# A change to a kernel

A Trainium2 kernel in raw Bass. Each change is traced through the code before it is run; then its result is given, and at the end why.

## The inputs

The reference program's inputs, by name, type and shape:

~~~text
r_dense_features: float32 [512, 128]
ids: int32 [512, 26]
tbl_0: float32 [1000, 128]
tbl_1: float32 [1000, 128]
tbl_2: float32 [125000, 128]
tbl_3: float32 [1000, 128]
tbl_4: float32 [12500, 128]
tbl_5: float32 [12500, 128]
tbl_6: float32 [1000, 128]
tbl_7: float32 [1250, 128]
tbl_8: float32 [1000, 128]
tbl_9: float32 [12500, 128]
tbl_10: float32 [12500, 128]
tbl_11: float32 [1000, 128]
tbl_12: float32 [1000, 128]
tbl_13: float32 [1250, 128]
tbl_14: float32 [1000, 128]
tbl_15: float32 [1000, 128]
tbl_16: float32 [1000, 128]
tbl_17: float32 [12500, 128]
tbl_18: float32 [1000, 128]
tbl_19: float32 [12500, 128]
tbl_20: float32 [1000, 128]
tbl_21: float32 [1250, 128]
tbl_22: float32 [1250, 128]
tbl_23: float32 [1250, 128]
tbl_24: float32 [12500, 128]
tbl_25: float32 [1250, 128]
W_top1: float32 [607, 512]
b_top1: float32 [512]
W_top2: float32 [512, 256]
b_top2: float32 [256]
W_top3: float32 [256, 1]
~~~

## The kernel

This version passes the check below.

~~~python
from contextlib import ExitStack
import numpy as np
import concourse.bass as bass
from concourse import mybir
P = 128
QUAD = 32
BATCH, DIM, SPARSE = 512, 128, 26
FEATS = SPARSE + 1
TILES = BATCH // P
HID1, HID2 = 512, 256
N1, N2 = HID1 // P, HID2 // P
BANK = 512
LAST = TILES - 1
ONEHOT_TABLES = (0, 1, 3, 6, 8, 11, 12, 14, 15, 16)
ONEHOTS = len(ONEHOT_TABLES)
ROWS = 1000
RCHUNKS = 8
PADDED = P * RCHUNKS
RAW_BUFS = 3
ROW_BUFS = 3
SPLIT_BUFS = 3
IDS_BUFS = 2
DVE_CHUNKS = 6
SLOTS = 32
DENSE_SLOT = 2
PAIR_SLOTS = ((4, 7), (9, 10), (0, 1), (3, 5), (6, 8))
COPIED = (2, 4, 7, 9, 10)
FIRST_GATHERED = 1 + ONEHOTS
GROUP = 4
GROUPS = [range(p, p + GROUP) for p in range(FIRST_GATHERED, FEATS, GROUP)]
FIELD_AT = {DENSE_SLOT: 0}
FIELD_AT.update(zip([slot for pair in PAIR_SLOTS for slot in pair], [1 + n for n in ONEHOT_TABLES]))
FIELD_AT.update(zip(range(FIRST_GATHERED, FEATS), [1 + n for n in range(SPARSE) if n not in ONEHOT_TABLES]))
ZCHUNKS = 4
CUT = (3, 9, 16, 22)
ABOVE = ((0, 6, 7, 13), (3, 5, 8, 10), (11, 12, 15, 16), (14, 17, 18, 21))
BELOW = ((13, 19, 20, 26), (22, 23, 24, 25), (0, 1, 3, 4), (5, 6, 8, 9))
ZCOPIES = 2 * len(CUT)
AFTER_LOOKUP = [[(0, 0)], [(0, 1)], [(0, 2)], [(0, 3)], [], [(1, 0)], [(1, 1)], [(1, 2)], [(1, 3)], [(2, 0)]]
def quads(cols):
    a, b, c, d = cols
    if a + d == b + c:
        return a, c - a, b - a
    raise ValueError(cols)
def tower(nc, dense, ids, oh_ids, tables, w_inter, w_dense, b1, w2, b2, w3, out):
    fp32, fp32r, i32 = mybir.dt.float32, mybir.dt.float32r, mybir.dt.int32
    ALU, ACT = mybir.AluOpType, mybir.ActivationFunctionType
    with ExitStack() as ctx:
        def sb(name, shape, dt=fp32):
            return ctx.enter_context(nc.sbuf_tensor(name, shape, dt))
        def pb(name, cols):
            return ctx.enter_context(nc.psum_tensor(name, [P, cols], fp32))
        def sem(name):
            return ctx.enter_context(nc.semaphore(name))
        ids_sb = sb("ids_sb", [P, TILES * SPARSE], i32)
        oh_ids_rows = sb("oh_ids_rows", [ONEHOTS, BATCH], i32)
        oh_ids_r = sb("oh_ids_r", [ONEHOTS, BATCH], fp32r)
        row_pick = sb("row_pick", [ONEHOTS, ONEHOTS, P], fp32r)
        rowno_i = sb("rowno_i", [P, RCHUNKS], i32)
        rowno = sb("rowno", [P, RCHUNKS])
        minus_rowno = sb("minus_rowno", [P, RCHUNKS])
        ids_all = sb("ids_all", [P, IDS_BUFS, BATCH], i32)
        table_sb = sb("table_sb", [P, RAW_BUFS, RCHUNKS * DIM])
        table_hi = sb("table_hi", [P, SPLIT_BUFS, RCHUNKS * DIM], fp32r)
        table_lo = sb("table_lo", [P, SPLIT_BUFS, RCHUNKS * DIM], fp32r)
        onehot = sb("onehot", [P, 2, RCHUNKS, BATCH], fp32r)
        dense_sb = sb("dense_sb", [P, TILES, DIM])
        gathered = sb("gathered", [P, ROW_BUFS, FEATS - FIRST_GATHERED, DIM])
        featT = sb("featT", [P, BATCH, SLOTS])
        denseT = sb("denseT", [P, BATCH])
        zT = sb("zT", [P, ZCHUNKS, BATCH])
        w_inter_sb = sb("w_inter_sb", [P, ZCHUNKS, HID1])
        w_dense_sb = sb("w_dense_sb", [P, 2, HID1])
        w2_sb = sb("w2_sb", [P, N1, HID2])
        w3_sb = sb("w3_sb", [P, N2])
        b1_sb = sb("b1_sb", [P, N1])
        b2_sb = sb("b2_sb", [P, N2])
        h1 = sb("h1", [P, N1, P])
        h2 = sb("h2", [P, N2, P])
        y_sb = sb("y_sb", [1, BATCH])
        ident = sb("ident", [P, P])
        fill_ps = [pb(f"fill_ps{i}", BANK) for i in range(2)]
        gram_ps = [pb(f"gram_ps{i}", 2 * BANK) for i in range(2)]
        h1_ps = pb("h1_ps", BANK)
        h2_ps = pb("h2_ps", BANK)
        ids_in = sem("ids_in")
        dense_in = sem("dense_in")
        table_in = [sem(f"table_in{k}") for k in range(ONEHOTS)]
        oh_rows_in = sem("oh_rows_in")
        ids_all_in = [sem(f"ids_all_in{i}") for i in range(IDS_BUFS)]
        oh_rows_ready = sem("oh_rows_ready")
        row_pick_ready = sem("row_pick_ready")
        rowno_int = sem("rowno_int")
        minus_ready = sem("minus_ready")
        rowno_ready = sem("rowno_ready")
        hi_ready = sem("hi_ready")
        lo_ready = sem("lo_ready")
        ids_for_dve = sem("ids_for_dve")
        onehot_dve = sem("onehot_dve")
        onehot_act = sem("onehot_act")
        id_off_ready = sem("id_off_ready")
        onehot_used = sem("onehot_used")
        lookup_read = sem("lookup_read")
        copied = sem("copied")
        w_inter_in = sem("w_inter_in")
        w_dense_in = sem("w_dense_in")
        w2_in = sem("w2_in")
        small_in = sem("small_in")
        rows_in = [[sem(f"rows_in{t}_{g}") for g in range(len(GROUPS))] for t in range(TILES)]
        ident_zero = sem("ident_zero")
        ident_ready = sem("ident_ready")
        dsum_ready = sem("dsum_ready")
        denseT_ready = sem("denseT_ready")
        filled = [sem(f"filled{i}") for i in range(2)]
        fill_read = [sem(f"fill_read{i}") for i in range(2)]
        gram_ready = sem("gram_ready")
        z_dve = sem("z_dve")
        z_act = sem("z_act")
        h1_psum = sem("h1_psum")
        h1_psum_last = sem("h1_psum_last")
        h1_ready = sem("h1_ready")
        h1_act = sem("h1_act")
        h2_psum = sem("h2_psum")
        h2_ready = sem("h2_ready")
        y_psum = sem("y_psum")
        y_ready = sem("y_ready")
        out_done = sem("out_done")
        block = ctx.enter_context(nc.Block())
        def fill_no(t, g):
            return 1 + t * len(GROUPS) + g
        def dve_reads(t, g):
            return fill_no(t, g) % 2 == 0
        def fills_of_bank(bank, upto):
            return (upto - bank + 1) // 2
        def transposed(n):
            return n // 2 + 1
        def ids_ps(k):
            return (h1_ps, h2_ps)[k % 2][:, :]
        def lookup_ps(k):
            return gram_ps[k // 2 % 2][:, k % 2 * BANK:k % 2 * BANK + BATCH]
        def lookup_pair(pair):
            return gram_ps[pair % 2][:, :].rearrange("d (f b) -> d b f", f=2)
        def pair_target(pair, slots):
            return featT[:, :, slots[0]:slots[1] + 1:slots[1] - slots[0]]
        def group_source(bank, g):
            return fill_ps[bank][:, :].rearrange("d (f b) -> d b f", f=GROUP)
        def group_target(t, g):
            first = GROUPS[g][0]
            return featT[:, t * P:(t + 1) * P, first:first + GROUP]
        def z_source(t, j, cols, rows):
            first, outer, inner = quads(cols)
            at = gram_ps[t % 2][QUAD * j:QUAD * j + rows, first:first + 1]
            return bass.AP(tensor=at.tensor, offset=at.offset,
                           ap=[at.ap[0], [outer, 2], [inner, 2], [SLOTS, QUAD]])
        def z_target(t, j, q, rows):
            b0 = t * P + j * QUAD
            return zT[QUAD * q:QUAD * q + rows, :, b0:b0 + QUAD].rearrange("i (c e) s -> i c e s", c=2)
        def layer1_ps(t, n):
            if t == LAST and n >= N1 // 2:
                return gram_ps[(LAST + 1) % 2][:, (n - N1 // 2) * P:(n - N1 // 2 + 1) * P]
            return h1_ps[:, n * P:(n + 1) * P]
        @block.sync
        def _(sp):
            def load_table(k):
                if k >= RAW_BUFS:
                    sp.wait_ge(hi_ready, k - RAW_BUFS + 1)
                    sp.wait_ge(lo_ready, k - RAW_BUFS + 1)
                rows = tables[ONEHOT_TABLES[k]].rearrange("(p c) d -> p (c d)", c=RCHUNKS)
                sp.dma_start(table_sb[:, k % RAW_BUFS, :], rows).then_inc(table_in[k], 16)
            def spread_ids(k):
                if k >= IDS_BUFS:
                    sp.wait_ge(id_off_ready, (RCHUNKS - DVE_CHUNKS) * (k - IDS_BUFS + 1))
                sp.dma_start(ids_all[:, k % IDS_BUFS, :], oh_ids[k].partition_broadcast(P)) \
                    .then_inc(ids_all_in[k % IDS_BUFS], 16)
            sp.dma_start(ids_sb[:, :], ids).then_inc(ids_in, 16)
            load_table(0)
            spread_ids(0)
            load_table(1)
            spread_ids(1)
            sp.dma_start(dense_sb[:, :, :], dense.rearrange("(t p) d -> p t d", p=P)).then_inc(dense_in, 16)
            for k in range(2, ONEHOTS):
                load_table(k)
                spread_ids(k)
                if k == 5:
                    sp.dma_start(w_dense_sb[:, :, :], w_dense).then_inc(w_dense_in, 16)
                    sp.dma_start(w3_sb[:, :], w3).then_inc(small_in, 16)
                    sp.dma_start(b1_sb[:, :], b1).then_inc(small_in, 16)
                    sp.dma_start(b2_sb[:, :], b2).then_inc(small_in, 16)
            sp.dma_start(w_inter_sb[:, :, :], w_inter).then_inc(w_inter_in, 16)
            sp.dma_start(w2_sb[:, :, :], w2.rearrange("(k p) n -> p k n", p=P)).then_inc(w2_in, 16)
            sp.wait_ge(y_ready, TILES)
            sp.dma_start(out.rearrange("b a -> a b"), y_sb[:, :]).then_inc(out_done, 16)
            sp.wait_ge(out_done, 16)
        @block.gpsimd
        def _(pool):
            pool.memset(ident[:, :], 0.0).then_inc(ident_zero, 1)
            pool.iota(rowno_i[:, :], pattern=[[1, RCHUNKS]], base=0, channel_multiplier=RCHUNKS) \
                .then_inc(rowno_int, 1)
            pool.wait_ge(ident_zero, 1)
            pool.affine_select(out=ident[:, :], in_=ident[:, :], compare_op=ALU.not_equal, fill=1.0,
                               base=0, pattern=[[-1, P]], channel_multiplier=1).then_inc(ident_ready, 1)
            pool.wait_ge(ids_in, 16)
            for t in range(TILES):
                if t >= ROW_BUFS:
                    for bank in range(2):
                        pool.wait_ge(filled[bank], fills_of_bank(bank, fill_no(t - ROW_BUFS, len(GROUPS) - 1) + 1))
                for g, group in enumerate(GROUPS):
                    for pos in group:
                        table = FIELD_AT[pos] - 1
                        col = t * SPARSE + table
                        pool.indirect_dma_start(
                            out=gathered[:, t % ROW_BUFS, pos - FIRST_GATHERED, :], out_offset=None, in_=tables[table],
                            in_offset=bass.IndirectOffsetOnAxis(ap=ids_sb[:, col:col + 1], axis=0),
                        ).then_inc(rows_in[t][g], 16)
        @block.scalar
        def _(act):
            act.dma_start(oh_ids_rows[:, :], oh_ids).then_inc(oh_rows_in, 16)
            def pair_to_featT(pair):
                act.wait_ge(onehot_used, RCHUNKS * 2 * (pair + 1))
                if PAIR_SLOTS[pair][0] in COPIED:
                    copy = FEATS + COPIED.index(PAIR_SLOTS[pair][0])
                    nc.scalar.activation(pair_target(pair, (copy, copy + 1)), lookup_pair(pair), ACT.Copy) \
                        .then_inc(copied, 1)
                nc.scalar.activation(pair_target(pair, PAIR_SLOTS[pair]), lookup_pair(pair), ACT.Copy) \
                    .then_inc(lookup_read, 2)
            def fill_to_featT(t, g):
                n = fill_no(t, g)
                if not dve_reads(t, g):
                    act.wait_ge(filled[n % 2], transposed(n))
                    nc.scalar.activation(group_target(t, g), group_source(n % 2, g), ACT.Copy) \
                        .then_inc(fill_read[n % 2], 1)
            def products_to_zT(t, half):
                j = 2 + half
                act.wait_ge(gram_ready, t + 1)
                for q in range(4):
                    nc.scalar.activation(z_target(t, j, q, QUAD), z_source(t, j, BELOW[q], QUAD), ACT.Copy) \
                        .then_inc(z_act, 1)
                for q in range(4):
                    act.wait_ge(z_act, ZCOPIES * (2 * t + half) + q + 1)
                    nc.scalar.activation(z_target(t, j, q, CUT[q]), z_source(t, j, ABOVE[q], CUT[q]), ACT.Copy) \
                        .then_inc(z_act, 1)
            def hidden1_last_half():
                act.wait_ge(h1_psum_last, 1)
                for n in range(N1 // 2, N1):
                    nc.scalar.activation(h1[:, n, :], layer1_ps(LAST, n), ACT.Relu, bias=b1_sb[:, n:n + 1]) \
                        .then_inc(h1_act, 1)
            def hidden2(t):
                act.wait_ge(h2_psum, t + 1)
                for n in range(N2):
                    nc.scalar.activation(h2[:, n, :], h2_ps[:, n * P:(n + 1) * P], ACT.Relu,
                                         bias=b2_sb[:, n:n + 1]).then_inc(h2_ready, 1)
            def high_parts(k):
                act.wait_ge(table_in[k], 16)
                if k >= SPLIT_BUFS:
                    act.wait_ge(onehot_used, RCHUNKS * (k - SPLIT_BUFS + 1))
                nc.scalar.activation(table_hi[:, k % SPLIT_BUFS, :], table_sb[:, k % RAW_BUFS, :], ACT.Copy).then_inc(hi_ready, 1)
            act.wait_ge(rowno_int, 1)
            nc.scalar.activation(minus_rowno[:, :], rowno_i[:, :], ACT.Copy, scale=-1.0).then_inc(minus_ready, 1)
            act.wait_ge(oh_rows_in, 16)
            nc.scalar.activation(oh_ids_r[:, :], oh_ids_rows[:, :], ACT.Copy).then_inc(oh_rows_ready, 1)
            high_parts(0)
            act.wait_ge(minus_ready, 1)
            for k in range(ONEHOTS):
                act.wait_ge(ids_all_in[k % IDS_BUFS], 16 * (k // IDS_BUFS + 1))
                if k >= 2:
                    act.wait_ge(onehot_used, RCHUNKS * (k - 1))
                for c in range(DVE_CHUNKS, RCHUNKS):
                    nc.scalar.activation(onehot[:, k % 2, c, :], ids_all[:, k % IDS_BUFS, :], ACT.Abs,
                                         bias=minus_rowno[:, c:c + 1]).then_inc(id_off_ready, 1)
                act.wait_ge(id_off_ready, (RCHUNKS - DVE_CHUNKS) * (k + 1))
                nc.scalar.activation(onehot[:, k % 2, DVE_CHUNKS:, :], onehot[:, k % 2, DVE_CHUNKS:, :].bitcast(fp32), ACT.Relu,
                                     bias=1.0, scale=-1.0).then_inc(onehot_act, RCHUNKS - DVE_CHUNKS)
                if k + 1 < ONEHOTS:
                    high_parts(k + 1)
                if k == 1:
                    act.wait_ge(filled[0], 1)
                    nc.scalar.activation(denseT[:, :], fill_ps[0][:, :], ACT.Copy).then_inc(denseT_ready, 1)
                    nc.scalar.activation(featT[:, :, FEATS], fill_ps[0][:, :], ACT.Copy).then_inc(copied, 1)
                    nc.scalar.activation(featT[:, :, DENSE_SLOT], fill_ps[0][:, :], ACT.Copy).then_inc(fill_read[0], 1)
                if k >= 2 and k % 2 == 0:
                    pair_to_featT(k // 2 - 1)
                if k >= 1:
                    for t, g in AFTER_LOOKUP[k - 1]:
                        fill_to_featT(t, g)
            pair_to_featT(ONEHOTS // 2 - 1)
            for t, g in AFTER_LOOKUP[ONEHOTS - 1]:
                fill_to_featT(t, g)
            act.wait_ge(small_in, 48)
            products_to_zT(0, 0)
            products_to_zT(0, 1)
            for g in (1, 2, 3):
                fill_to_featT(2, g)
            products_to_zT(1, 0)
            products_to_zT(1, 1)
            hidden2(0)
            for g in (0, 1):
                fill_to_featT(3, g)
            products_to_zT(2, 0)
            products_to_zT(2, 1)
            hidden2(1)
            for g in (2, 3):
                fill_to_featT(3, g)
            products_to_zT(3, 0)
            products_to_zT(3, 1)
            hidden2(2)
            hidden1_last_half()
            hidden2(LAST)
        @block.vector
        def _(dve):
            def fill_to_featT(t, g):
                n = fill_no(t, g)
                if dve_reads(t, g):
                    dve.wait_ge(filled[0], transposed(n))
                    nc.vector.tensor_copy(group_target(t, g), group_source(0, g)).then_inc(fill_read[0], 1)
            def products_to_zT(t, half):
                j = half
                dve.wait_ge(gram_ready, t + 1)
                for q in range(4):
                    nc.vector.tensor_copy(z_target(t, j, q, QUAD), z_source(t, j, BELOW[q], QUAD)).then_inc(z_dve, 1)
                for q in range(4):
                    dve.wait_ge(z_dve, ZCOPIES * (2 * t + half) + q + 1)
                    nc.vector.tensor_copy(z_target(t, j, q, CUT[q]), z_source(t, j, ABOVE[q], CUT[q])).then_inc(z_dve, 1)
            def hidden1(t):
                dve.wait_ge(h1_psum, t + 1)
                for n in range(N1 // 2 if t == LAST else N1):
                    nc.vector.tensor_scalar(h1[:, n, :], layer1_ps(t, n), b1_sb[:, n:n + 1], 0.0,
                                            ALU.add, ALU.max).then_inc(h1_ready, 1)
            def scores(t):
                dve.wait_ge(y_psum, t + 1)
                nc.vector.tensor_copy(y_sb[0:1, t * P:(t + 1) * P], h2_ps[0:1, N2 * P:(N2 + 1) * P]) \
                    .then_inc(y_ready, 1)
            def compare(k, c0, c1):
                of_chunks = [P, c1 - c0, BATCH]
                nc.vector.tensor_tensor(onehot[:, k % 2, c0:c1, :], ids_ps(k).unsqueeze(1).to_broadcast(of_chunks),
                                        rowno[:, c0:c1].unsqueeze(2).to_broadcast(of_chunks),
                                        ALU.is_equal).then_inc(onehot_dve, c1 - c0)
            def low_parts(k):
                dve.wait_ge(hi_ready, k + 1)
                nc.vector.tensor_tensor(table_lo[:, k % SPLIT_BUFS, :], table_sb[:, k % RAW_BUFS, :],
                                        table_hi[:, k % SPLIT_BUFS, :].bitcast(fp32), ALU.subtract).then_inc(lo_ready, 1)
            dve.wait_ge(ident_ready, 1)
            of_pick = [ONEHOTS, ONEHOTS, P]
            nc.vector.tensor_copy(row_pick[:, :, :], ident[0:ONEHOTS, 0:ONEHOTS].unsqueeze(2).to_broadcast(of_pick)) \
                .then_inc(row_pick_ready, 1)
            dve.wait_ge(rowno_int, 1)
            nc.vector.tensor_copy(rowno[:, :], rowno_i[:, :]).then_inc(rowno_ready, 1)
            dve.wait_ge(rowno_ready, 1)
            for k in range(ONEHOTS):
                dve.wait_ge(ids_for_dve, k + 1)
                if k >= 2:
                    dve.wait_ge(onehot_used, RCHUNKS * (k - 1))
                if k == 0:
                    compare(0, 0, DVE_CHUNKS // 2)
                    low_parts(0)
                    compare(0, DVE_CHUNKS // 2, DVE_CHUNKS)
                else:
                    compare(k, 0, DVE_CHUNKS)
                    low_parts(k)
                if k >= 1:
                    for t, g in AFTER_LOOKUP[k - 1]:
                        fill_to_featT(t, g)
            for t, g in AFTER_LOOKUP[ONEHOTS - 1]:
                fill_to_featT(t, g)
            dve.wait_ge(w_dense_in, 16)
            nc.vector.tensor_tensor(w_dense_sb[:, 0, :], w_dense_sb[:, 0, :], w_dense_sb[:, 1, :], ALU.add) \
                .then_inc(dsum_ready, 1)
            dve.wait_ge(small_in, 48)
            products_to_zT(0, 0)
            products_to_zT(0, 1)
            for g in (1, 2, 3):
                fill_to_featT(2, g)
            products_to_zT(1, 0)
            hidden1(0)
            products_to_zT(1, 1)
            for g in (0, 1):
                fill_to_featT(3, g)
            products_to_zT(2, 0)
            hidden1(1)
            products_to_zT(2, 1)
            scores(0)
            for g in (2, 3):
                fill_to_featT(3, g)
            hidden1(2)
            products_to_zT(3, 0)
            products_to_zT(3, 1)
            scores(1)
            scores(2)
            hidden1(LAST)
            scores(LAST)
        @block.tensor
        def _(pe):
            def lookup(k):
                if k >= 4:
                    pe.wait_ge(lookup_read, k // 2 * 2 - 2)
                pe.wait_ge(lo_ready, k + 1)
                pe.wait_ge(hi_ready, k + 1)
                for c in range(RCHUNKS):
                    rows = slice(c * DIM, (c + 1) * DIM)
                    if c < DVE_CHUNKS:
                        pe.wait_ge(onehot_dve, DVE_CHUNKS * k + c + 1)
                    else:
                        pe.wait_ge(onehot_act, (RCHUNKS - DVE_CHUNKS) * (k + 1))
                    nc.tensor.matmul(lookup_ps(k), table_hi[:, k % SPLIT_BUFS, rows], onehot[:, k % 2, c, :],
                                     start=(c == 0), stop=False)
                    last = nc.tensor.matmul(lookup_ps(k), table_lo[:, k % SPLIT_BUFS, rows], onehot[:, k % 2, c, :],
                                            start=False, stop=(c == RCHUNKS - 1))
                    last.then_inc(onehot_used, 1)
            def spread_ids(k):
                if k == 0:
                    pe.wait_ge(row_pick_ready, 1)
                    pe.wait_ge(oh_rows_ready, 1)
                if k >= 2:
                    pe.wait_ge(onehot_dve, DVE_CHUNKS * (k - 1))
                nc.tensor.matmul(ids_ps(k), row_pick[:, k, :], oh_ids_r[:, :], start=True, stop=True) \
                    .then_inc(ids_for_dve, 1)
            def fill(t, g):
                n = fill_no(t, g)
                pe.wait_ge(rows_in[t][g], 16 * len(GROUPS[g]))
                if n >= 2:
                    pe.wait_ge(fill_read[n % 2], n // 2)
                for i, pos in enumerate(GROUPS[g]):
                    last = nc.tensor.transpose(fill_ps[n % 2][:, i * P:(i + 1) * P],
                                               gathered[:, t % ROW_BUFS, pos - FIRST_GATHERED, :], ident[:, :])
                last.then_inc(filled[n % 2], 1)
            def fills_in_featT(upto):
                for bank in range(2):
                    pe.wait_ge(fill_read[bank], fills_of_bank(bank, upto))
            def products(t, part):
                if part == 0:
                    fills_in_featT(fill_no(t, len(GROUPS) - 1) + 1)
                    if t == 0:
                        pe.wait_ge(lookup_read, ONEHOTS)
                        pe.wait_ge(copied, len(COPIED) // 2 + 1)
                    if t >= 2:
                        pe.wait_ge(z_dve, 2 * ZCOPIES * (t - 1))
                        pe.wait_ge(z_act, 2 * ZCOPIES * (t - 1))
                for s in range(part * QUAD // 4, (part + 1) * QUAD // 4):
                    for j in range(4):
                        b = t * P + j * QUAD + s
                        last = nc.tensor.matmul(gram_ps[t % 2][QUAD * j:QUAD * (j + 1), SLOTS * s:SLOTS * s + FEATS],
                                                featT[:, b, :], featT[:, b, 0:FEATS], start=True, stop=True)
                if part == 3:
                    last.then_inc(gram_ready, 1)
            def layer1_dense(t):
                if t == 0:
                    pe.wait_ge(dsum_ready, 1)
                    pe.wait_ge(denseT_ready, 1)
                if t > 0:
                    pe.wait_ge(h1_ready, N1 * t)
                if t == LAST:
                    pe.wait_ge(z_dve, 2 * ZCOPIES * LAST)
                    pe.wait_ge(z_act, 2 * ZCOPIES * LAST)
                for n in range(N1):
                    nc.tensor.matmul(layer1_ps(t, n), w_dense_sb[:, 0, n * P:(n + 1) * P], denseT[:, t * P:(t + 1) * P],
                                     start=(n == 0 or (t == LAST and n == N1 // 2)), stop=False, skip_group_check=True)
            def layer1(t, n):
                if t == 0 and n == 0:
                    pe.wait_ge(w_inter_in, 16)
                if n == 0:
                    pe.wait_ge(z_dve, 2 * ZCOPIES * (t + 1))
                    pe.wait_ge(z_act, 2 * ZCOPIES * (t + 1))
                for c in range(ZCHUNKS):
                    last = nc.tensor.matmul(layer1_ps(t, n), w_inter_sb[:, c, n * P:(n + 1) * P],
                                            zT[:, c, t * P:(t + 1) * P],
                                            start=False, stop=(c == ZCHUNKS - 1), skip_group_check=True)
                if n == (N1 // 2 if t == LAST else N1) - 1:
                    last.then_inc(h1_psum, 1)
                elif n == N1 - 1:
                    last.then_inc(h1_psum_last, 1)
            def layer2(t):
                if t == 0:
                    pe.wait_ge(w2_in, 16)
                if t > 0:
                    pe.wait_ge(y_ready, t)
                for half in range(2):
                    if half == 0 or t < LAST:
                        pe.wait_ge(h1_ready, N1 * t + (half + 1) * N1 // 2)
                    else:
                        pe.wait_ge(h1_act, N1 // 2)
                    for n in range(N2):
                        for k in range(half * N1 // 2, (half + 1) * N1 // 2):
                            last = nc.tensor.matmul(h2_ps[:, n * P:(n + 1) * P], w2_sb[:, k, n * P:(n + 1) * P],
                                                    h1[:, k, :], start=(n == 0 and k == 0), stop=(k == N1 - 1),
                                                    skip_group_check=True)
                last.then_inc(h2_psum, 1)
            def layer3(t):
                if t == 0:
                    pe.wait_ge(small_in, 48)
                pe.wait_ge(h2_ready, N2 * (t + 1))
                for k in range(N2):
                    last = nc.tensor.matmul(h2_ps[0:1, N2 * P:(N2 + 1) * P], w3_sb[:, k:k + 1], h2[:, k, :],
                                            start=(k == 0), stop=(k == N2 - 1))
                last.then_inc(y_psum, 1)
            spread_ids(0)
            spread_ids(1)
            for k in range(ONEHOTS):
                lookup(k)
                if k + 2 < ONEHOTS:
                    spread_ids(k + 2)
                if k == 0:
                    pe.wait_ge(ident_ready, 1)
                    pe.wait_ge(dense_in, 16)
                    for t in range(TILES):
                        last = nc.tensor.transpose(fill_ps[0][:, t * P:(t + 1) * P], dense_sb[:, t, :], ident[:, :])
                    last.then_inc(filled[0], 1)
                for t, g in AFTER_LOOKUP[k]:
                    fill(t, g)
            for part in range(4):
                products(0, part)
            for g in (1, 2, 3):
                fill(2, g)
            products(1, 0)
            products(1, 1)
            layer1_dense(0)
            layer1(0, 0)
            products(1, 2)
            layer1(0, 1)
            products(1, 3)
            layer1(0, 2)
            layer1(0, 3)
            products(2, 0)
            products(2, 1)
            layer2(0)
            layer1_dense(1)
            layer1(1, 0)
            products(2, 2)
            layer1(1, 1)
            products(2, 3)
            layer1(1, 2)
            layer1(1, 3)
            fill(3, 0)
            fill(3, 1)
            layer3(0)
            layer2(1)
            layer1_dense(2)
            for n in range(N1):
                layer1(2, n)
            fill(3, 2)
            fill(3, 3)
            for part in range(4):
                products(3, part)
            layer3(1)
            layer2(2)
            layer3(2)
            layer1_dense(LAST)
            for n in range(N1):
                layer1(LAST, n)
            layer2(LAST)
            layer3(LAST)
def first_layer_layout(w1):
    w = np.zeros((P, ZCHUNKS, HID1), w1.dtype)
    placed = set()
    for q in range(4):
        for c in range(ZCHUNKS):
            for r in range(QUAD):
                column = ABOVE[q][c] if r < CUT[q] else BELOW[q][c]
                other = r if r < FEATS else COPIED[r - FEATS]
                lo, hi = sorted((FIELD_AT[column], FIELD_AT[other]))
                if lo != hi and (lo, hi) not in placed:
                    placed.add((lo, hi))
                    pair = lo * FEATS - lo * (lo + 1) // 2 + (hi - lo - 1)
                    w[QUAD * q + r, c] = w1[DIM + pair]
    assert len(placed) == FEATS * (FEATS - 1) // 2
    return w
def kernel(**inputs):
    import numpy as _np
    import concourse.bacc as _bacc
    from concourse import mybir as _mybir
    from concourse.bass_utils import run_bass_kernel_spmd as _run
    arr = {k: _np.ascontiguousarray(v) for k, v in inputs.items()}
    w1 = arr["W_top1"]
    data = {
        "dense": arr["r_dense_features"],
        "ids": _np.ascontiguousarray(arr["ids"].reshape(TILES, P, SPARSE).transpose(1, 0, 2).reshape(P, -1)),
        **{f"tbl_{n}": arr[f"tbl_{n}"] for n in range(SPARSE) if n not in ONEHOT_TABLES},
        **{f"tbl_{n}": _np.concatenate([arr[f"tbl_{n}"], _np.zeros((PADDED - ROWS, DIM), arr[f"tbl_{n}"].dtype)])
           for n in ONEHOT_TABLES},
        "oh_ids": _np.ascontiguousarray(arr["ids"][:, list(ONEHOT_TABLES)].T),
        "w_inter": first_layer_layout(w1),
        "w_dense": _np.ascontiguousarray(_np.stack([w1[:DIM], w1[-DIM:]], axis=1)),
        "b1": _np.ascontiguousarray(arr["b_top1"].reshape(N1, P).T),
        "w2": arr["W_top2"],
        "b2": _np.ascontiguousarray(arr["b_top2"].reshape(N2, P).T),
        "w3": _np.ascontiguousarray(arr["W_top3"].reshape(N2, P).T),
    }
    nc = _bacc.Bacc("TRN2", target_bir_lowering=False, num_devices=1)
    ap = {k: nc.dram_tensor(k, v.shape, _mybir.dt.from_np(v.dtype), kind="ExternalInput").ap()
          for k, v in data.items()}
    out = nc.dram_tensor("scores", (BATCH, 1), _mybir.dt.float32, kind="ExternalOutput").ap()
    tower(nc, ap["dense"], ap["ids"], ap["oh_ids"], [ap[f"tbl_{n}"] for n in range(SPARSE)], ap["w_inter"], ap["w_dense"],
          ap["b1"], ap["w2"], ap["b2"], ap["w3"], out)
    r = _run(nc, [data], core_ids=[0])
    return r.results[0]["scores"]
~~~

## The check

Each version is built for the chip and then run in the instruction-level simulator with its race detector on. The run must end, and the outputs must be finite and agree with the reference within bounds. A version can fail by a data race, a semaphore race, a deadlock, NaN or inf, wrong values, a read of memory that it has not written, or a refusal by the build. The simulator fills memory that was never written with NaN and refuses most reads of bytes that still belong to an earlier tile. The race detector takes semaphore waits and drains, with what follows from them, as order. Queue order serves between TensorE's matmuls and transposes, except in the row-tile case below; on another engine it does not order a compute instruction's write after an earlier compute instruction's read, whatever the distance. It also counts as data races, when nothing orders them, two engines on one PSUM bank and 32-partition quadrant, reads included; two matmuls from different row tiles of one tiling mode into one bank and quadrant; and two Pool instructions in which different Q7 cores both read or both write the same 16 partitions, the cores being counted from each operand's start partition. A wait on an engine's compute instruction covers its earlier compute instructions. Most reads of SBUF or PSUM bytes last written under another tensor's name are refused, padding included.

## Change 1, to the kernel above

~~~diff
--- before.py
+++ after.py
@@ -36,13 +36,13 @@
 ABOVE = ((0, 6, 7, 13), (3, 5, 8, 10), (11, 12, 15, 16), (14, 17, 18, 21))
 BELOW = ((13, 19, 20, 26), (22, 23, 24, 25), (0, 1, 3, 4), (5, 6, 8, 9))
 ZCOPIES = 2 * len(CUT)
-AFTER_LOOKUP = [[(0, 0)], [(0, 1)], [(0, 2)], [(0, 3)], [], [(1, 0)], [(1, 1)], [(1, 2)], [(1, 3)], [(2, 0)]]
+AFTER_LOOKUP = [[], [(0, 0)], [(0, 1)], [(0, 2)], [(0, 3)], [(1, 0)], [(1, 1)], [], [], []]
 def quads(cols):
     a, b, c, d = cols
     if a + d == b + c:
         return a, c - a, b - a
     raise ValueError(cols)
-def tower(nc, dense, ids, oh_ids, tables, w_inter, w_dense, b1, w2, b2, w3, out):
+def tower(nc, dense, ids, oh_ids, tables, w_inter, w_dense, small, w2, out):
     fp32, fp32r, i32 = mybir.dt.float32, mybir.dt.float32r, mybir.dt.int32
     ALU, ACT = mybir.AluOpType, mybir.ActivationFunctionType
     with ExitStack() as ctx:
@@ -72,11 +72,10 @@
         w_inter_sb = sb("w_inter_sb", [P, ZCHUNKS, HID1])
         w_dense_sb = sb("w_dense_sb", [P, 2, HID1])
         w2_sb = sb("w2_sb", [P, N1, HID2])
-        w3_sb = sb("w3_sb", [P, N2])
-        b1_sb = sb("b1_sb", [P, N1])
-        b2_sb = sb("b2_sb", [P, N2])
+        small_sb = sb("small_sb", [P, N1 + 2 * N2])
+        b1_sb, b2_sb, w3_sb = small_sb[:, 0:N1], small_sb[:, N1:N1 + N2], small_sb[:, N1 + N2:N1 + 2 * N2]
         h1 = sb("h1", [P, N1, P])
-        h2 = sb("h2", [P, N2, P])
+        h2 = sb("h2", [P, N2, BATCH])
         y_sb = sb("y_sb", [1, BATCH])
         ident = sb("ident", [P, P])
         fill_ps = [pb(f"fill_ps{i}", BANK) for i in range(2)]
@@ -99,8 +98,9 @@
         onehot_dve = sem("onehot_dve")
         onehot_act = sem("onehot_act")
         id_off_ready = sem("id_off_ready")
-        onehot_used = sem("onehot_used")
+        lookup_done = sem("lookup_done")
         lookup_read = sem("lookup_read")
+        last_pair_read = sem("last_pair_read")
         copied = sem("copied")
         w_inter_in = sem("w_inter_in")
         w_dense_in = sem("w_dense_in")
@@ -177,18 +177,16 @@
             spread_ids(0)
             load_table(1)
             spread_ids(1)
-            sp.dma_start(dense_sb[:, :, :], dense.rearrange("(t p) d -> p t d", p=P)).then_inc(dense_in, 16)
+            sp.dma_start(dense_sb[:, :, :], dense).then_inc(dense_in, 16)
             for k in range(2, ONEHOTS):
                 load_table(k)
                 spread_ids(k)
                 if k == 5:
                     sp.dma_start(w_dense_sb[:, :, :], w_dense).then_inc(w_dense_in, 16)
-                    sp.dma_start(w3_sb[:, :], w3).then_inc(small_in, 16)
-                    sp.dma_start(b1_sb[:, :], b1).then_inc(small_in, 16)
-                    sp.dma_start(b2_sb[:, :], b2).then_inc(small_in, 16)
+                    sp.dma_start(small_sb[:, :], small).then_inc(small_in, 16)
             sp.dma_start(w_inter_sb[:, :, :], w_inter).then_inc(w_inter_in, 16)
-            sp.dma_start(w2_sb[:, :, :], w2.rearrange("(k p) n -> p k n", p=P)).then_inc(w2_in, 16)
-            sp.wait_ge(y_ready, TILES)
+            sp.dma_start(w2_sb[:, :, :], w2).then_inc(w2_in, 16)
+            sp.wait_ge(y_ready, 2)
             sp.dma_start(out.rearrange("b a -> a b"), y_sb[:, :]).then_inc(out_done, 16)
             sp.wait_ge(out_done, 16)
         @block.gpsimd
@@ -216,7 +214,7 @@
         def _(act):
             act.dma_start(oh_ids_rows[:, :], oh_ids).then_inc(oh_rows_in, 16)
             def pair_to_featT(pair):
-                act.wait_ge(onehot_used, RCHUNKS * 2 * (pair + 1))
+                act.wait_ge(lookup_done, 2 * (pair + 1))
                 if PAIR_SLOTS[pair][0] in COPIED:
                     copy = FEATS + COPIED.index(PAIR_SLOTS[pair][0])
                     nc.scalar.activation(pair_target(pair, (copy, copy + 1)), lookup_pair(pair), ACT.Copy) \
@@ -247,12 +245,12 @@
             def hidden2(t):
                 act.wait_ge(h2_psum, t + 1)
                 for n in range(N2):
-                    nc.scalar.activation(h2[:, n, :], h2_ps[:, n * P:(n + 1) * P], ACT.Relu,
+                    nc.scalar.activation(h2[:, n, t * P:(t + 1) * P], h2_ps[:, n * P:(n + 1) * P], ACT.Relu,
                                          bias=b2_sb[:, n:n + 1]).then_inc(h2_ready, 1)
             def high_parts(k):
                 act.wait_ge(table_in[k], 16)
                 if k >= SPLIT_BUFS:
-                    act.wait_ge(onehot_used, RCHUNKS * (k - SPLIT_BUFS + 1))
+                    act.wait_ge(lookup_done, k - SPLIT_BUFS + 1)
                 nc.scalar.activation(table_hi[:, k % SPLIT_BUFS, :], table_sb[:, k % RAW_BUFS, :], ACT.Copy).then_inc(hi_ready, 1)
             act.wait_ge(rowno_int, 1)
             nc.scalar.activation(minus_rowno[:, :], rowno_i[:, :], ACT.Copy, scale=-1.0).then_inc(minus_ready, 1)
@@ -263,7 +261,7 @@
             for k in range(ONEHOTS):
                 act.wait_ge(ids_all_in[k % IDS_BUFS], 16 * (k // IDS_BUFS + 1))
                 if k >= 2:
-                    act.wait_ge(onehot_used, RCHUNKS * (k - 1))
+                    act.wait_ge(lookup_done, k - 1)
                 for c in range(DVE_CHUNKS, RCHUNKS):
                     nc.scalar.activation(onehot[:, k % 2, c, :], ids_all[:, k % IDS_BUFS, :], ACT.Abs,
                                          bias=minus_rowno[:, c:c + 1]).then_inc(id_off_ready, 1)
@@ -282,24 +280,27 @@
                 if k >= 1:
                     for t, g in AFTER_LOOKUP[k - 1]:
                         fill_to_featT(t, g)
-            pair_to_featT(ONEHOTS // 2 - 1)
-            for t, g in AFTER_LOOKUP[ONEHOTS - 1]:
-                fill_to_featT(t, g)
-            act.wait_ge(small_in, 48)
+            last_slots = PAIR_SLOTS[-1]
+            act.wait_ge(lookup_done, ONEHOTS - 1)
+            nc.scalar.activation(featT[:, :, last_slots[0]], lookup_ps(ONEHOTS - 2), ACT.Copy).then_inc(last_pair_read, 1)
+            act.wait_ge(lookup_done, ONEHOTS)
+            for batch in (slice(0, P), slice(P, BATCH)):
+                nc.scalar.activation(featT[:, batch, last_slots[1]], lookup_ps(ONEHOTS - 1)[:, batch], ACT.Copy) \
+                    .then_inc(last_pair_read, 1)
+            fill_to_featT(1, 2)
+            act.wait_ge(small_in, 16)
+            fill_to_featT(2, 0)
             products_to_zT(0, 0)
             products_to_zT(0, 1)
-            for g in (1, 2, 3):
-                fill_to_featT(2, g)
             products_to_zT(1, 0)
+            fill_to_featT(2, 2)
             products_to_zT(1, 1)
             hidden2(0)
-            for g in (0, 1):
-                fill_to_featT(3, g)
             products_to_zT(2, 0)
+            fill_to_featT(3, 0)
             products_to_zT(2, 1)
             hidden2(1)
-            for g in (2, 3):
-                fill_to_featT(3, g)
+            fill_to_featT(3, 2)
             products_to_zT(3, 0)
             products_to_zT(3, 1)
             hidden2(2)
@@ -325,10 +326,9 @@
                 for n in range(N1 // 2 if t == LAST else N1):
                     nc.vector.tensor_scalar(h1[:, n, :], layer1_ps(t, n), b1_sb[:, n:n + 1], 0.0,
                                             ALU.add, ALU.max).then_inc(h1_ready, 1)
-            def scores(t):
-                dve.wait_ge(y_psum, t + 1)
-                nc.vector.tensor_copy(y_sb[0:1, t * P:(t + 1) * P], h2_ps[0:1, N2 * P:(N2 + 1) * P]) \
-                    .then_inc(y_ready, 1)
+            def scores(bank, first, count):
+                dve.wait_ge(y_psum, 2 - bank)
+                nc.vector.tensor_copy(y_sb[0:1, first:first + count], fill_ps[bank][0:1, 0:count]).then_inc(y_ready, 1)
             def compare(k, c0, c1):
                 of_chunks = [P, c1 - c0, BATCH]
                 nc.vector.tensor_tensor(onehot[:, k % 2, c0:c1, :], ids_ps(k).unsqueeze(1).to_broadcast(of_chunks),
@@ -348,7 +348,7 @@
             for k in range(ONEHOTS):
                 dve.wait_ge(ids_for_dve, k + 1)
                 if k >= 2:
-                    dve.wait_ge(onehot_used, RCHUNKS * (k - 1))
+                    dve.wait_ge(lookup_done, k - 1)
                 if k == 0:
                     compare(0, 0, DVE_CHUNKS // 2)
                     low_parts(0)
@@ -364,29 +364,26 @@
             dve.wait_ge(w_dense_in, 16)
             nc.vector.tensor_tensor(w_dense_sb[:, 0, :], w_dense_sb[:, 0, :], w_dense_sb[:, 1, :], ALU.add) \
                 .then_inc(dsum_ready, 1)
-            dve.wait_ge(small_in, 48)
+            dve.wait_ge(small_in, 16)
+            fill_to_featT(1, 3)
             products_to_zT(0, 0)
             products_to_zT(0, 1)
-            for g in (1, 2, 3):
-                fill_to_featT(2, g)
+            fill_to_featT(2, 1)
             products_to_zT(1, 0)
+            fill_to_featT(2, 3)
             hidden1(0)
             products_to_zT(1, 1)
-            for g in (0, 1):
-                fill_to_featT(3, g)
             products_to_zT(2, 0)
             hidden1(1)
+            fill_to_featT(3, 1)
             products_to_zT(2, 1)
-            scores(0)
-            for g in (2, 3):
-                fill_to_featT(3, g)
+            fill_to_featT(3, 3)
             hidden1(2)
             products_to_zT(3, 0)
             products_to_zT(3, 1)
-            scores(1)
-            scores(2)
             hidden1(LAST)
-            scores(LAST)
+            scores(1, 0, LAST * P)
+            scores(0, LAST * P, P)
         @block.tensor
         def _(pe):
             def lookup(k):
@@ -404,7 +401,7 @@
                                      start=(c == 0), stop=False)
                     last = nc.tensor.matmul(lookup_ps(k), table_lo[:, k % SPLIT_BUFS, rows], onehot[:, k % 2, c, :],
                                             start=False, stop=(c == RCHUNKS - 1))
-                    last.then_inc(onehot_used, 1)
+                last.then_inc(lookup_done, 1)
             def spread_ids(k):
                 if k == 0:
                     pe.wait_ge(row_pick_ready, 1)
@@ -429,8 +426,11 @@
                 if part == 0:
                     fills_in_featT(fill_no(t, len(GROUPS) - 1) + 1)
                     if t == 0:
-                        pe.wait_ge(lookup_read, ONEHOTS)
+                        pe.wait_ge(lookup_read, ONEHOTS - 2)
+                        pe.wait_ge(last_pair_read, 2)
                         pe.wait_ge(copied, len(COPIED) // 2 + 1)
+                    if t == 1:
+                        pe.wait_ge(last_pair_read, 3)
                     if t >= 2:
                         pe.wait_ge(z_dve, 2 * ZCOPIES * (t - 1))
                         pe.wait_ge(z_act, 2 * ZCOPIES * (t - 1))
@@ -471,7 +471,7 @@
                 if t == 0:
                     pe.wait_ge(w2_in, 16)
                 if t > 0:
-                    pe.wait_ge(y_ready, t)
+                    pe.wait_ge(h2_ready, N2 * t)
                 for half in range(2):
                     if half == 0 or t < LAST:
                         pe.wait_ge(h1_ready, N1 * t + (half + 1) * N1 // 2)
@@ -483,12 +483,12 @@
                                                     h1[:, k, :], start=(n == 0 and k == 0), stop=(k == N1 - 1),
                                                     skip_group_check=True)
                 last.then_inc(h2_psum, 1)
-            def layer3(t):
-                if t == 0:
-                    pe.wait_ge(small_in, 48)
-                pe.wait_ge(h2_ready, N2 * (t + 1))
+            def layer3(bank, first, count):
+                if bank == 1:
+                    fills_in_featT(fill_no(LAST, len(GROUPS) - 1) + 1)
+                pe.wait_ge(h2_ready, N2 * (first + count) // P)
                 for k in range(N2):
-                    last = nc.tensor.matmul(h2_ps[0:1, N2 * P:(N2 + 1) * P], w3_sb[:, k:k + 1], h2[:, k, :],
+                    last = nc.tensor.matmul(fill_ps[bank][0:1, 0:count], w3_sb[:, k:k + 1], h2[:, k, first:first + count],
                                             start=(k == 0), stop=(k == N2 - 1))
                 last.then_inc(y_psum, 1)
             spread_ids(0)
@@ -505,18 +505,24 @@
                     last.then_inc(filled[0], 1)
                 for t, g in AFTER_LOOKUP[k]:
                     fill(t, g)
-            for part in range(4):
-                products(0, part)
-            for g in (1, 2, 3):
-                fill(2, g)
+            products(0, 0)
+            fill(1, 2)
+            products(0, 1)
+            fill(1, 3)
+            products(0, 2)
+            fill(2, 0)
+            products(0, 3)
+            layer1_dense(0)
             products(1, 0)
+            fill(2, 1)
             products(1, 1)
-            layer1_dense(0)
             layer1(0, 0)
             products(1, 2)
             layer1(0, 1)
             products(1, 3)
+            fill(2, 2)
             layer1(0, 2)
+            fill(2, 3)
             layer1(0, 3)
             products(2, 0)
             products(2, 1)
@@ -527,10 +533,9 @@
             layer1(1, 1)
             products(2, 3)
             layer1(1, 2)
+            fill(3, 0)
             layer1(1, 3)
-            fill(3, 0)
             fill(3, 1)
-            layer3(0)
             layer2(1)
             layer1_dense(2)
             for n in range(N1):
@@ -539,14 +544,13 @@
             fill(3, 3)
             for part in range(4):
                 products(3, part)
-            layer3(1)
             layer2(2)
-            layer3(2)
             layer1_dense(LAST)
             for n in range(N1):
                 layer1(LAST, n)
+            layer3(1, 0, LAST * P)
             layer2(LAST)
-            layer3(LAST)
+            layer3(0, LAST * P, P)
 def first_layer_layout(w1):
     w = np.zeros((P, ZCHUNKS, HID1), w1.dtype)
     placed = set()
@@ -570,7 +574,7 @@
     arr = {k: _np.ascontiguousarray(v) for k, v in inputs.items()}
     w1 = arr["W_top1"]
     data = {
-        "dense": arr["r_dense_features"],
+        "dense": _np.ascontiguousarray(arr["r_dense_features"].reshape(TILES, P, DIM).transpose(1, 0, 2)),
         "ids": _np.ascontiguousarray(arr["ids"].reshape(TILES, P, SPARSE).transpose(1, 0, 2).reshape(P, -1)),
         **{f"tbl_{n}": arr[f"tbl_{n}"] for n in range(SPARSE) if n not in ONEHOT_TABLES},
         **{f"tbl_{n}": _np.concatenate([arr[f"tbl_{n}"], _np.zeros((PADDED - ROWS, DIM), arr[f"tbl_{n}"].dtype)])
@@ -578,16 +582,15 @@
         "oh_ids": _np.ascontiguousarray(arr["ids"][:, list(ONEHOT_TABLES)].T),
         "w_inter": first_layer_layout(w1),
         "w_dense": _np.ascontiguousarray(_np.stack([w1[:DIM], w1[-DIM:]], axis=1)),
-        "b1": _np.ascontiguousarray(arr["b_top1"].reshape(N1, P).T),
-        "w2": arr["W_top2"],
-        "b2": _np.ascontiguousarray(arr["b_top2"].reshape(N2, P).T),
-        "w3": _np.ascontiguousarray(arr["W_top3"].reshape(N2, P).T),
+        "small": _np.ascontiguousarray(_np.concatenate(
+            [arr["b_top1"].reshape(N1, P).T, arr["b_top2"].reshape(N2, P).T, arr["W_top3"].reshape(N2, P).T], axis=1)),
+        "w2": _np.ascontiguousarray(arr["W_top2"].reshape(N1, P, HID2).transpose(1, 0, 2)),
     }
     nc = _bacc.Bacc("TRN2", target_bir_lowering=False, num_devices=1)
     ap = {k: nc.dram_tensor(k, v.shape, _mybir.dt.from_np(v.dtype), kind="ExternalInput").ap()
           for k, v in data.items()}
     out = nc.dram_tensor("scores", (BATCH, 1), _mybir.dt.float32, kind="ExternalOutput").ap()
     tower(nc, ap["dense"], ap["ids"], ap["oh_ids"], [ap[f"tbl_{n}"] for n in range(SPARSE)], ap["w_inter"], ap["w_dense"],
-          ap["b1"], ap["w2"], ap["b2"], ap["w3"], out)
+          ap["small"], ap["w2"], out)
     r = _run(nc, [data], core_ids=[0])
     return r.results[0]["scores"]
~~~

### Trace

1. The diff in order.
   - `AFTER_LOOKUP` now holds seven fills, (0,0) to (1,1), after lookups 1 to 6.
   - `b1`, `b2` and `w3` merge into `small_sb` [128, 8]; `small_in` now counts 16.
   - `h2` widens to `BATCH` columns.
   - `onehot_used` (8 per lookup) becomes `lookup_done` (1 per lookup).
   - `last_pair_read` is new. ACT copies the last pair (slots 6 and 8) in three instructions.
   - `dense` and `w2` are laid out on the host.
   - `scores` and `layer3` now use `fill_ps[1]` and `fill_ps[0]` and run twice; SP waits `y_ready` 2.
   - `products(0, 0)` waits `lookup_read` 8 and `last_pair_read` 2; `products(1, 0)` waits `last_pair_read` 3.
   - The fills from (1,2) on are re-interleaved on PE, ACT and DVE.
   - `layer2` waits `h2_ready` in place of `y_ready`.

2. Host layouts. `small` is 4 + 2 + 2 = 8 columns in the order b1, b2, w3, and the views take 0:4, 4:6 and 6:8. `dense` becomes [P, TILES, DIM] with row t*128+p at [p, t], as before. `w2` becomes [p, k, n], the same mapping as the old rearrange. One DMA gives 16 on `small_in`. PE reads w3 in `layer3` with no wait of its own, but `h2_ready` comes from ACT after its `small_in` wait, so that is ordered.

3. `lookup_done`. Can a one-hot slot be rewritten too early? At k = 2 both ACT and DVE wait 1, so lookup 0 is finished. At k = 9 they wait 8, so lookup 7, the last user of slot 1, is finished. `high_parts(3)` waits 1, covering lookup 0 in `table_hi` slot 0; `high_parts(9)` waits 7, covering lookup 6. `low_parts(k)` follows the DVE wait of k-1, which is more than k-2. `pair_to_featT(pair)` waits 2(pair+1). These hold.

4. `lookup_read`. Pairs 0 to 3 give 2 each, total 8. `lookup(8)` and `lookup(9)` wait 6, which is pair 2, the previous user of `gram_ps[0]`. `copied` gets one from `FEATS` and one each from pairs (4,7) and (9,10), total 3, equal to `len(COPIED) // 2 + 1`.

5. The split last pair, PSUM side. `lookup_ps(8)` is `gram_ps[8 // 2 % 2]` = `gram_ps[0]`, columns 0:512, the first bank. `lookup_ps(9)` is columns 512:1024, the second bank. ACT reads the first after `lookup_done` 9, while PE may be writing lookup 9 in the other bank, so no bank is shared. After `lookup_done` 10, copy two reads columns 512:640 and copy three reads columns 640:1024. They bring `last_pair_read` to 2 and 3.

6. What does PE write after `last_pair_read` 2? `products(0, part)` writes `gram_ps[0][QUAD*j..., SLOTS*s : SLOTS*s+27]`.
   - Part 0: s = 0..7, columns 0 to 250, first bank. Copy one is covered by the wait.
   - Part 1: s = 8..15, columns 256 to 506, first bank.
   - Part 2: s = 16..23, columns 512 to 762, second bank, on all four quadrants.
   - Part 3: s = 24..31, columns 768 to 1018, second bank.

   Copy three reads columns 640:1024 of that second bank on 128 partitions. Part 2 overwrites bytes 640 onward and shares the bank throughout. The question is whether any wait before part 2 covers copy three.

7. PE's waits between `products(0, 0)` and `products(0, 2)`:
   - `fill(1, 2)`: n = 7, waits `rows_in[1][2]` 64 and `fill_read[1]` 3. Those three are n = 1, 3, 5. The n = 5 read is (1,0), in `AFTER_LOOKUP[5]`, executed by ACT in its k = 6 trip, well before the last-pair copies.
   - `products(0, 1)`: part 1 has no wait.
   - `fill(1, 3)`: n = 8, waits `fill_read[0]` 4. Those are n = 0 (ACT, k = 1) and n = 2, 4, 6 (DVE). The n = 6 read is (1,1), in DVE's k = 7 trip.
   - `products(0, 2)`: no wait, as only `part == 0` has them.

   The row gathers for t = 1 are issued by Pool without waits on ACT. DVE's k = 7 trip had waited `lookup_done` 6 and, on ACT, `hi_ready` 8 from `high_parts(7)`, which precedes copy three.

8. Could a later wait be the one that closes it? `fill(2, 0)`, n = 9, waits `fill_read[1]` 4, whose fourth increment is ACT's `fill_to_featT(1, 2)`, which follows copy three. That would cover part 3, but it stands after `products(0, 2)`. `products(1, 0)` waits `last_pair_read` 3, later still. So copy three's read and the PE writes of part 2 have no order between them. The PSUM page of the Trainium skill says that a TensorE write and a ScalarE read on one bank and quadrant must be kept apart, since the hardware neither stalls nor arbitrates.

9. The `featT` side of the same split: copy three writes batches 128:512 of slot 8, `products(0, ·)` reads batches 0:128, and `products(1, 0)` waits 3. That part is complete; the gap is only in PSUM.

10. Deadlock. `fill(2, 1)` (n = 10) needs `fill_read[0]` 5, the n = 8 read, which DVE does before `products_to_zT(0, 0)`. `fill(2, 2)` needs n = 9, read by ACT before its first z copies. `fill(2, 3)` needs n = 10, before DVE's `products_to_zT(1, 0)`. `fill(3, 0)` needs n = 11, after ACT's z(1,0), for which `gram_ready` 2 is already issued. `fill(3, 2)` needs n = 13, after ACT's z(2,0), with `gram_ready` 3 issued. `fill(3, 3)` needs n = 14, after `hidden1(1)`, whose `h1_psum` 2 is issued. No cycle appears.

11. The tail. `layer3(1, 0, 384)` waits all fills read and `h2_ready` 2*384//128 = 6; 384 fp32 columns fit a bank. `layer3(0, 384, 128)` waits 8. `scores(1, ...)` waits `y_psum` 1 and `scores(0, ...)` 2, matching PE's order. `layer2(t)` waits `h2_ready` 2t before rewriting `h2_ps`. `hidden1(t)` rewrites `h1` after `h1_psum` t+1, whose matmul follows `layer2(t-1)` on PE.

12. Weighing. Values would probably be right in simulated time, since a 384-column copy is short beside the 64 matmuls of parts 0 and 1. The race detector, however, takes only waits and drains, with what follows from them, as order between these two engines, and step 7 found none. Everything else closed. The forecast is a data race on the second bank of `gram_ps[0]`, between ACT's third last-pair copy and `products(0, 2)`.

Verdict before the run: it fails with a data race (chance of passing: 4 in 100).

### Result

The version failed with a data race.

~~~text
PsumBankConflict: PSUM bank conflict (core 0): PE WRITE(gram_ps0) and the earlier Activation READ(gram_ps0) both use PSUM bank 3, partitions 0-31, and nothing orders them: the earlier instruction is Activation instruction #58 and engine PE is only synchronized with Activation instructions through #57.
Prior Instruction I-423 : ACT Activation out=[dt.float32@featT_set+4104:[[16384, 128], [32, 384]]] in=[dt.float32@gram_ps0_set+640:[[1024, 128], [1, 384]], 0, 1, 0] func=ActivationFunctionType.Copy  update:S[last_pair_read]++1
Current Instruction I-1165 :  PE Matmult out=[dt.float32@gram_ps0_set+512:[[1024, 32], [1, 27]]] in=[dt.float32@featT_set+512:[[16384, 128], [1, 27]], dt.float32@featT_set+512:[[16384, 128], [1, 32]]] start_tensor_calc=True stop_tensor_calc=True tile_size=(128, 32) tile_position=(0, 0) 
~~~

## Trying a fix

Steps 6 to 8 found this fault: I-1165, writing from column 512, is the first matmul of `products(0, 2)`; I-423, Activation #58, is copy three, and PE is synchronized only through #57. Part 2 needs `last_pair_read` 3, leaving the early start of parts 0 and 1 intact.

~~~diff
--- before.py
+++ after.py
@@ -435,4 +435,6 @@
                         pe.wait_ge(z_dve, 2 * ZCOPIES * (t - 1))
                         pe.wait_ge(z_act, 2 * ZCOPIES * (t - 1))
+                if t == 0 and part == 2:
+                    pe.wait_ge(last_pair_read, 3)
                 for s in range(part * QUAD // 4, (part + 1) * QUAD // 4):
                     for j in range(4):
~~~

The wait stands before the first matmul of `products(0, 2)` and covers all three last-pair copies, so parts 2 and 3 follow every ACT read of that bank. Copy three needs only `lookup_done` 10, already issued by PE, so no cycle arises. The wait of `products(1, 0)` stays, now redundant. The remaining risk is a second fault hidden in the reordered fills or the new score tail; their counts close when recounted. Chance of passing: 93 in 100.

The patched version passed the check.

The pass confirms the diagnosis, with the patched version not run on a chip. The patch cures the fault: it adds the one missing edge. It gives up the overlap of `products(0, 2)` with copy three; parts 0 and 1, `fill(1, 2)` and `fill(1, 3)` may still overlap it. Asking for 3 at `part == 0` would also close the race, but hold those back too. That the wait of `products(1, 0)` is redundant follows from PE's program order, not from the pass, since the version without it was not run.

## Why change 1 failed

The deciding rule is the checker's: two engines on one PSUM bank and quadrant need an order from semaphore waits or drains, reads included. In the original kernel `pe.wait_ge(lookup_read, ONEHOTS)` waited for the whole last pair before any product matmul.

The Trainium skill's PSUM page makes the hazard real: TensorE writing while ScalarE reads raises `PSUM_COLLISION` and can corrupt the read. PE could also overwrite columns from 640 on before they are read. A chip would be harmed whenever the two overlap; how often is not run.

The trace in hindsight. Steps 6 to 8 decided it: they placed part 2 in the second bank and found that the first wait covering copy three stands after `products(0, 2)`.

Step 1 is false in "`AFTER_LOOKUP` now holds seven fills": the printed list holds six, (0,0) to (0,3), (1,0) and (1,1). Nothing later rests on it. Step 6 says "bytes 640 onward", but 640 is a column of fp32 elements; the overlap it finds stands.

Step 12's guess that values "would probably be right in simulated time" is not run. The patched version differs only in one added wait, so its pass supports the closures on `lookup_done`, fill order and the tail in the simulator.

To carry over. When one PSUM read is split so that a consumer may start after the first pieces, check every bank and quadrant that the consumer writes before a wait that covers the remaining pieces against the pieces still unread, and not only the SBUF rows it reads.
